# Quantised GELU layer, conditioned attention, gated feed-forward and hypernetwork-generated adapter stages

A Trainium2 kernel in raw Bass, and a series of changes to it. Each change is traced through the code, then its result is given.

The kernel keeps the whole token array in `X` in SBUF and runs a preparation block and four sections, with adapter weights passed from the first section to the last through the DRAM tensor `scratch`. Each section gives every engine it uses its own `body(n, odd)`, which `pipeline` issues in Python for the first and last blocks and inside a `Fori` loop, two blocks per trip, for the rest. Many matrix operands are split into F32R `_hi` and `_lo` parts, which the scalar engine and mostly the pool or vector engine produce, and `three_pass` multiplies them on the tensor engine. Many buffers are double-buffered by the parity of the block or step, and explicit semaphores order the engines, with counts that grow with the block index. In the attention section a block is 256 tokens, that is four sequences of 64, and there are 16 blocks.

## The inputs

The reference program's inputs, by name, type and shape:

~~~text
x: float32 [64, 64, 256]
cond_256: float32 [64, 64]
L0_cond_norm_w: float32 [256, 64]
L0_cond_up_w: float32 [2048, 256]
L0_cond_down_w: float32 [256, 1024]
L1_cond_attn_gamma_w: float32 [256, 64]
L1_cond_attn_beta_w: float32 [256, 64]
L1_cond_W_q: float32 [256, 256]
L1_cond_W_k: float32 [256, 256]
L1_cond_W_v: float32 [256, 256]
L1_cond_W_o: float32 [256, 256]
L1_cond_attn_alpha_w: float32 [256, 64]
L1_cond_ffn_gamma_w: float32 [256, 64]
L1_cond_ffn_beta_w: float32 [256, 64]
L1_cond_gate_w: float32 [1024, 256]
L1_cond_hidden_w: float32 [1024, 256]
L1_cond_out_w: float32 [256, 1024]
L1_cond_out_b: float32 [256]
L1_cond_ffn_alpha_w: float32 [256, 64]
L2_cond_weight: float32 [256]
L2_cond_bias: float32 [256]
L2_cond_lin_w: float32 [256, 64]
L2_cond_lin_b: float32 [256]
L3_cond_Wd: float32 [128, 256]
L3_cond_bd: float32 [128]
L3_cond_Wu: float32 [256, 128]
L3_cond_bu: float32 [256]
L3_cond_Wdd: float32 [32768, 64]
L3_cond_bdd: float32 [32768]
L3_cond_Wdu: float32 [32768, 64]
L3_cond_bdu: float32 [32768]
~~~

## The kernel

This version passes the check below. Parts that the changes do not touch are left out, as marked.

~~~python
from contextlib import ExitStack
import numpy as np
import concourse.bass as bass
from concourse import mybir
F32 = mybir.dt.float32
F32R = mybir.dt.float32r
BF16 = mybir.dt.bfloat16
I32 = mybir.dt.int32
ALU = mybir.AluOpType
ACT = mybir.ActivationFunctionType
AX = mybir.AxisListType
P = 128
NB, L, D = 64, 64, 256
C = 64
FF = 1024
BN = 128
DC = D // P
FC = FF // P
TILES = NB * L // P
HYPER = BN * D
MAGIC = 1.5 * 2.0 ** 23
RSQRT_SEED = float(0x5F3759DF)
SCORE_SCALE = (16 / 256) ** 0.5
C_NORM, C_AG, C_AB, C_AA, C_FG, C_FB, C_FA, C_LIN = range(8)
def wait(eng, sem, value):
    if isinstance(value, int) and value <= 0:
        return
    eng.wait_ge(sem, value)
def exists(index, count):
    return not isinstance(index, int) or 0 <= index < count
def at(index, size=1):
    if isinstance(index, int):
        return slice(index, index + size)
    return bass.ds(index, size)
def pipeline(eng, before, blocks, after, body):
    for n in range(-before, 2):
        body(n, n % 2)
    with eng.Fori(1, blocks // 2 - 1) as pair:
        for odd in range(2):
            body(pair * 2 + odd, odd)
    for n in range(blocks - 2, blocks + after):
        body(n, n % 2)
# ... lines 43 to 47 left out
def build(nc, x, cond_t, cond_w, vectors, masks, w_up, w_down, w_attn, w_ffn, w_hyper, w_base, out):
    scratch = nc.dram_tensor("adapter_weights", (P, HYPER), F32, kind="Internal").ap()
    x_tiles = x.rearrange("(i p) d -> p i d", p=P)
    out_tiles = out.rearrange("(i p) d -> p i d", p=P)
    with ExitStack() as whole:
        def sem(name):
            return whole.enter_context(nc.semaphore(name))
        def sbuf(stack, name, shape, dtype=F32):
            return stack.enter_context(nc.sbuf_tensor(name, shape, dtype))
        def psum(stack, name, shape, dtype=F32):
            return stack.enter_context(nc.psum_tensor(name, shape, dtype))
        X = sbuf(whole, "X", [P, TILES, D])
# ... lines 60 to 64 left out
        CT = sbuf(whole, "CT", [P, 8, DC, NB])
# ... lines 66 to 79 left out
        rsqrt_count = [0]
        def rsqrt_all(dve, source, scale, eps):
            half_i, nh, y = newton[:, 0].bitcast(I32), newton[:, 1], newton[:, 2]
            t = newton[:, 0]
# ... lines 84 to 123 left out
        XG = TILES // 4
        with nc.Block() as block:
            @block.sync
            def _(sp):
                for src, dst in ((cond_t, cond_in), (cond_w, condw_in), (vectors, vec), (masks, mask)):
                    sp.dma_start(dst[:, :], src).then_inc(small_in, 16)
                for g in range(4):
                    cols = slice(g * FF // 2, (g + 1) * FF // 2)
                    sp.dma_start(up_in[:, :, cols], w_up[:, :, cols]).then_inc(up_ld[g], 16)
                sp.wait_ge(s_zero, 1)
                for h in range(2):
                    sp.dma_start(cond2[h * C:(h + 1) * C, h * NB:(h + 1) * NB], cond_t).then_inc(cond2_in, 16)
                sp.dma_start(base_in[:, :, :], w_base).then_inc(base_ld, 16)
            @block.gpsimd
            def _(pool):
                pool.memset(cond2[:, :], 0.0).then_inc(s_zero, 1)
                pool.memset(ident[:, :], 0.0).then_inc(s_ident, 1)
                pool.memset(ones[:, :], 1.0).then_inc(s_ones, 1)
                pool.memset(neg_magic[:, :], -MAGIC).then_inc(s_ones, 1)
                pool.wait_ge(s_ident, 1)
                pool.affine_select(out=ident[:, :], in_=ident[:, :], compare_op=ALU.not_equal, fill=1.0,
                                   base=0, pattern=[[-1, P]], channel_multiplier=1).then_inc(s_ident, 1)
                pool.wait_ge(s_hi, 6)
                pool.tensor_tensor(wb_lo[:, :, :, :].rearrange("p a b c -> p (a b c)"), attn_in[:, :],
                                   wb_hi[:, :, :, :].rearrange("p a b c -> p (a b c)").bitcast(F32), ALU.subtract)
            @block.scalar
            def _(act):
                act.dma_start(down_in[:, :], w_down).then_inc(down_ld, 16)
                for g in range(4):
                    act.dma_start(X[:, g * XG:(g + 1) * XG, :], x_tiles[:, g * XG:(g + 1) * XG, :]).then_inc(x_in[g], 16)
                act.dma_start(attn_in[:, :], w_attn).then_inc(attn_ld, 16)
                act.wait_ge(cond2_in, 32)
                act.activation(hc_hi[:, :], cond2[:, :], ACT.Identity).then_inc(s_hi, 1)
                for g in range(4):
                    cols = slice(g * FF // 2, (g + 1) * FF // 2)
                    act.wait_ge(up_ld[g], 16)
                    act.activation(wa_hi[:, :, cols], up_in[:, :, cols], ACT.Identity).then_inc(s_hi, 1)
                act.wait_ge(s_ct, 1)
                for c in range(DC):
                    act.activation(CT[:, C_LIN, c], ct_ps[:, C_LIN, c], ACT.Tanh, bias=lin_b[:, c:c + 1]).then_inc(s_tanh, 1)
                for i in range(TILES // 2):
                    act.wait_ge(x_in[2 * i // XG], 16)
                    if i:
                        act.wait_ge(s_sq, i)
                    act.activation(square[:, 0], X[:, 2 * i], ACT.Square,
                                   accum_out=sumsq[:, 2 * i:2 * i + 1]).then_inc(s_sq, 1)
                act.wait_ge(attn_ld, 16)
                act.activation(wb_hi[:, :, :, :].rearrange("p a b c -> p (a b c)"), attn_in[:, :],
                               ACT.Identity).then_inc(s_hi, 1)
            @block.tensor
            def _(pe):
                pe.wait_ge(small_in, 64)
                for i in range(8):
                    for c in range(DC):
                        ins = pe.matmul(ct_ps[:, i, c], condw_in[:, i * D + c * P:i * D + (c + 1) * P],
                                        cond_in[:, :], start=True, stop=True)
                ins.then_inc(s_ct, 1)
                pe.wait_ge(s_ones, 2)
                pe.wait_ge(s_abs, 1)
                pe.matmul(mean_ps[:, 0:1], ones[:, :], abs_sum[:, :], start=True, stop=True).then_inc(s_wsum, 1)
# ... lines 184 to 224 left out
        with ExitStack() as s:
# ... lines 226 to 257 left out
            BLOCKS = TILES // 4
            with nc.Block() as block:
                @block.sync
                def _(sp):
                    def load(T, r):
                        wait(sp, hy_lo_made, T - 1)
                        sp.dma_start(hy_in[:, r], w_hyper[:, at(T * 1024, 1024)]).then_inc(hy_ld[r], 16)
                    def body(n, odd):
                        for t in range(4):
                            T = n * 4 + t
                            if exists(T, TILES):
                                load(T, t % 2)
                            if exists(T - 3, TILES):
                                wait(sp, hy_ev_act, T - 2)
                                wait(sp, hy_ev_dve, T - 2)
                                sp.dma_start(scratch[:, at((T - 3) * 1024, 1024)],
                                             hy_out[:, (t + 1) % 2]).then_inc(hy_st[(t + 1) % 2], 16)
                    pipeline(sp, 0, BLOCKS, 1, body)
                    for i in range(2):
                        sp.wait_ge(hy_st[i], 16 * TILES // 2)
                @block.gpsimd
                def _(pool):
                    def body(n, odd):
                        for t in range(4):
                            T = n * 4 + t
                            if exists(T, TILES):
                                pool.wait_ge(hy_hi_made, T + 1)
                                wait(pool, hy_done, 2 * (T - 1))
                                pool.tensor_tensor(hy_lo[:, t % 2], hy_in[:, t % 2], hy_hi[:, t % 2].bitcast(F32),
                                                   ALU.subtract).then_inc(hy_lo_made, 1)
                            if t == 2 and exists(n + 1, BLOCKS):
                                wait(pool, hi_made, n + 2)
                                pool.tensor_tensor(h_lo[:, 1 - odd], h[:, :, :], h_hi[:, 1 - odd].bitcast(F32),
                                                   ALU.subtract).then_inc(lo_made, 1)
                    pipeline(pool, 1, BLOCKS, 0, body)
                @block.scalar
                def _(act):
                    act.activation(warm[:, :], neg_magic[:, :], ACT.Gelu)
                    def body(n, odd):
                        for t in range(4):
                            T = n * 4 + t
                            if exists(T - 2, TILES):
                                wait(act, q_turned, T - 1)
                                wait(act, down_done, T - 3)
                                act.activation(q_t[:, t % 2], tr_ps[:, :, :].rearrange("p a (b c) -> p (a b) c", c=P),
                                               ACT.Identity, bias=neg_magic[:, 0:1]).then_inc(qt_made, 1)
                            if exists(T, TILES):
                                act.wait_ge(up_done, 2 * T + 1)
# ... lines 306 to 309 left out
                                wait(act, hy_lo_made, T - 1)
                                act.activation(hy_hi[:, t % 2], hy_in[:, t % 2], ACT.Identity).then_inc(hy_hi_made, 1)
                                act.wait_ge(up_done, 2 * T + 2)
                                wait(act, prod_done, 2 * T)
                                act.activation(gelu[:, 1], u_ps[:, 3], ACT.Gelu).then_inc(gelu_done, 1)
                            if exists(T - 1, TILES):
# ... lines 316 to 319 left out
                                act.activation(hy_out[:, (t + 1) % 2, 0:512], hy_ps[:, :], ACT.Copy,
                                               scale=0.1).then_inc(hy_ev_act, 1)
                            if t == 2 and exists(n + 1, BLOCKS):
                                wait(act, h_made, n + 2)
                                wait(act, up_done, 8 * n)
                                wait(act, lo_made, n)
                                act.activation(h_hi[:, 1 - odd], h[:, :, :], ACT.Identity).then_inc(hi_made, 1)
                            if exists(T - 3, TILES):
                                wait(act, resid_done, T - 2)
# ... lines 329 to 333 left out
                def _(dve):
                    def body(n, odd):
                        for t in range(4):
                            T = n * 4 + t
# ... lines 338 to 356 left out
                            if exists(T - 2, TILES):
                                wait(dve, down_done, T - 1)
                                dve.scalar_tensor_tensor(out=X[:, at(T - 2)], in0=y_ps[:, 0:D].unsqueeze(1),
                                                         scalar=y_scale[:, (t + 2) % 4:(t + 2) % 4 + 1], in1=X[:, at(T - 2)],
                                                         op0=ALU.mult, op1=ALU.add).then_inc(resid_done, 1)
                            if exists(T, TILES):
                                dve.wait_ge(gelu_done, 2 * T + 2)
# ... lines 364 to 374 left out
                            if exists(T, TILES):
# ... lines 376 to 384 left out
                                dve.tensor_scalar(quant[:, r], prod[:, r], q_inv[:, r:r + 1], MAGIC,
                                                  ALU.mult, ALU.add).then_inc(quant_done, 1)
                    pipeline(dve, 1, BLOCKS, 1, body)
                @block.tensor
                def _(pe):
# ... lines 390 to 402 left out
                    def hyper(T, t, half):
                        if half == 0:
                            wait(pe, hy_lo_made, T + 1)
                            wait(pe, hy_ev_dve, T)
                        else:
                            wait(pe, hy_ev_act, T + 1)
                        cols = slice(half * 512, half * 512 + 512)
                        three_pass(pe, hy_ps[:, :], (hc_hi[:, :], hc_lo[:, :]),
                                   (hy_hi[:, t % 2, cols], hy_lo[:, t % 2, cols]), True, True).then_inc(hy_done, 1)
                    def body(n, odd):
                        for t in range(4):
                            T = n * 4 + t
# ... lines 415 to 433 left out
                            if exists(T - 1, TILES):
                                wait(pe, quant_done, T)
                                wait(pe, qt_made, T - 1)
                                wait(pe, h_made, n + (2 if t >= 1 else 1)) if not isinstance(n, int) else \
                                    wait(pe, h_made, min(BLOCKS, n + (2 if t >= 1 else 1)))
                                for f in range(FC):
                                    ins = pe.transpose(tr_ps[:, f // 4, (f % 4) * P:(f % 4 + 1) * P],
                                                       quant[:, (t + 1) % 2, f * P:(f + 1) * P], ident[:, :])
                                ins.then_inc(q_turned, 1)
                                hyper(T - 1, t + 1, 1)
                    pipeline(pe, 1, BLOCKS, 1, body)
        scope_a.close()
        scope_bc = ExitStack()
        wc_hi = sbuf(scope_bc, "wc_hi", [P, 6 * FF], F32R)
        wc_lo = sbuf(scope_bc, "wc_lo", [P, 6 * FF], F32R)
        with ExitStack() as s:
            TOK = 256
            SEQ = TOK // L
            BLOCKS = NB // SEQ
            xn = sbuf(s, "b_xn", [P, 2, D])
            h = sbuf(s, "b_h", [P, DC, TOK])
            h_hi = sbuf(s, "b_h_hi", [P, 2, DC, TOK], F32R)
            h_lo = sbuf(s, "b_h_lo", [P, 2, DC, TOK], F32R)
            q_hi = sbuf(s, "b_q_hi", [P, 2, DC * SEQ, 2, L], F32R)
            q_lo = sbuf(s, "b_q_lo", [P, 2, DC * SEQ, 2, L], F32R)
            k_hi = sbuf(s, "b_k_hi", [P, DC * SEQ, L], F32R)
            k_lo = sbuf(s, "b_k_lo", [P, DC * SEQ, L], F32R)
            km_hi = sbuf(s, "b_km_hi", [P, 2, DC * SEQ, 4, L], F32R)
            km_lo = sbuf(s, "b_km_lo", [P, 2, DC * SEQ, 4, L], F32R)
            v_raw = sbuf(s, "b_v_raw", [P, 2, D])
# ... lines 464 to 474 left out
            PIECE = 6 * FF // BLOCKS
# ... lines 476 to 482 left out
            O_SUMS = slice(0, 4 * 34)
            O_TURN = slice(256, 384)
# ... lines 485 to 488 left out
            km_hi_made, km_lo_made, v_made = sem("b_km_hi_made"), sem("b_km_lo_made"), sem("b_v_made")
            score_done, max_done, shift_done, exp_done = sem("b_score_done"), sem("b_max_done"), sem("b_shift_done"), sem("b_exp_done")
            p_turned, pt_made, pv_done, recip_done, on_made = (
                sem("b_p_turned"), sem("b_pt_made"), sem("b_pv_done"), sem("b_recip_done"), sem("b_on_made"))
            o_turned, o_hi_made, o_lo_made = sem("b_o_turned"), sem("b_o_hi_made"), sem("b_o_lo_made")
            proj_done, yt_made, y_turned, resid_done, sq_done = (
                sem("b_proj_done"), sem("b_yt_made"), sem("b_y_turned"), sem("b_resid_done"), sem("b_sq_done"))
            v_init, wc_made_hi, wc_made_lo = sem("b_v_init"), sem("b_wc_hi"), sem("b_wc_lo")
            wc_ld = [sem(f"b_wc_ld{i}") for i in range(2)]
            v_in = [sem(f"b_v_in{i}") for i in range(2)]
            with nc.Block() as block:
                @block.sync
                def _(sp):
                    sp.wait_ge(v_init, 3)
                    def body(n, odd):
                        if exists(n, BLOCKS):
                            wait(sp, wc_made_lo, n - 1)
                            sp.dma_start(wc_in[:, odd], w_ffn[:, at(n * PIECE, PIECE)]).then_inc(wc_ld[odd], 16)
                        if exists(n + 1, BLOCKS):
                            wait(sp, pv_done, 4 * n)
                            for two in range(2):
                                wait(sp, v_made, 2 * n + 3 + two)
                                for i in range(2):
                                    for j in range(2):
                                        sp.dma_start(v_bd[j * L:(j + 1) * L, 1 - odd, 2 * two + i, j, 0:16].rearrange("p a b -> p (a b)"),
                                                     v_raw[i * L:(i + 1) * L, two, j * P:(j + 1) * P]).then_inc(v_in[two], 16)
                    pipeline(sp, 1, BLOCKS, 0, body)
                @block.gpsimd
                def _(pool):
                    pool.memset(v_bd[:, :, :, :, :, :].rearrange("p a b c d e -> p (a b c d e)"), 0.0).then_inc(v_init, 1)
                    pool.wait_ge(v_init, 1)
                    for j in range(2):
                        pool.memset(v_bd[j * L:(j + 1) * L, :, :, j, 16].rearrange("p a b c -> p (a b) c"), 1.0).then_inc(v_init, 1)
                    pool.wait_ge(v_init, 3)
                    def body(n, odd):
                        for b in range(SEQ):
                            if b == 3 and exists(n + 2, BLOCKS):
                                wait(pool, hi_made, n + 3)
                                pool.tensor_tensor(h_lo[:, odd], h[:, :, :], h_hi[:, odd].bitcast(F32),
                                                   ALU.subtract).then_inc(lo_made, 1)
                        if exists(n, BLOCKS):
                            wait(pool, wc_made_hi, n + 1)
                            pool.tensor_tensor(wc_lo[:, at(n * PIECE, PIECE)], wc_in[:, odd],
                                               wc_hi[:, at(n * PIECE, PIECE)].bitcast(F32), ALU.subtract).then_inc(wc_made_lo, 1)
                    pipeline(pool, 2, BLOCKS, 0, body)
                @block.scalar
                def _(act):
                    act.activation(warm[:, :], ident[:, 0:1], ACT.Exp)
                    def body(n, odd):
                        for b in range(SEQ):
                            B = n * SEQ + b
                            if exists(B - 3, NB):
                                m_odd = odd if b == 3 else 1 - odd
                                col = slice(((b + 1) % 4) * L, ((b + 1) % 4) * L + L)
                                wait(act, o_turned, B - 2)
                                if b == 3:
                                    wait(act, proj_done, n - 1)
                                act.activation(o_hi[:, m_odd, :, col], o_ps[:, O_TURN].rearrange("p (a l) -> p a l", l=L),
                                               ACT.Identity).then_inc(o_hi_made, 1)
                            if exists(B - 1, NB):
                                wait(act, p_turned, B)
                                wait(act, pv_done, B - 2)
                                act.activation(prob_t[:, (b + 1) % 2].rearrange("p a b -> p (a b)"), pt_ps[:, :],
                                               ACT.Identity).then_inc(pt_made, 1)
                            if exists(B, NB):
                                wait(act, shift_done, B + 1)
                                wait(act, p_turned, B - 1)
                                act.activation(prob[:, b % 2], shifted[:, b % 2].rearrange("p a b -> p (a b)"),
                                               ACT.Exp).then_inc(exp_done, 1)
                            if b == 0 and exists(n + 1, BLOCKS):
                                wait(act, q_done, n + 2)
                                wait(act, score_done, 4 * n)
                                for half in range(2):
                                    ins = act.activation(q_hi[:, 1 - odd, :, half], g_ps[0][:, :].rearrange("p (a t) -> p a t", t=L),
                                                         ACT.Identity, scale=mask[:, 4 + half:5 + half])
                                ins.then_inc(q_hi_made, 1)
                            if b == 1 and exists(n + 1, BLOCKS):
                                wait(act, k_done, n + 2)
                                wait(act, km_hi_made, n + 1)
                                wait(act, km_lo_made, n + 1)
                                act.activation(k_hi[:, :, :].rearrange("p a b -> p (a b)"), g_ps[1][:, :], ACT.Identity).then_inc(k_hi_made, 1)
                                wait(act, k_hi_made, n + 2)
                                wait(act, score_done, 4 * n)
                                for j in range(4):
                                    ins = act.activation(km_hi[:, 1 - odd, :, j], k_hi[:, :, :].bitcast(F32), ACT.Identity,
                                                         scale=mask[:, j:j + 1])
                                ins.then_inc(km_hi_made, 1)
                            if b >= 2 and exists(n + 1, BLOCKS):
                                wait(act, v_done, 2 * n + b + 1)
                                wait(act, v_in[b % 2], 64 * (n + 1))
                                act.activation(v_raw[:, b % 2], g_ps[b % 2][:, 0:D], ACT.Identity).then_inc(v_made, 1)
                            if b == 3 and exists(n + 2, BLOCKS):
                                wait(act, h_made, n + 3)
                                wait(act, v_done, 2 * n + 2)
                                wait(act, lo_made, n + 1)
                                act.activation(h_hi[:, odd], h[:, :, :], ACT.Identity).then_inc(hi_made, 1)
                            if b == 1 and exists(n, BLOCKS):
                                wait(act, wc_ld[odd], ((n - odd) // 2 + 1) * 16)
                                act.activation(wc_hi[:, at(n * PIECE, PIECE)], wc_in[:, odd], ACT.Identity).then_inc(wc_made_hi, 1)
                            if b == 2 and exists(n - 2, BLOCKS):
                                wait(act, resid_done, n - 1)
                                wait(act, sq_done, n - 2)
                                for i in range(2):
                                    ins = act.activation(sq[:, i], X[:, at((n - 2) * 2 + i)], ACT.Square,
                                                         accum_out=sumsq[:, at((n - 2) * 2 + i)])
                                ins.then_inc(sq_done, 1)
                    pipeline(act, 2, BLOCKS, 2, body)
                @block.vector
                def _(dve):
                    rsqrt_all(dve, sumsq[:, :], 1.0 / D, 1e-6)
                    def body(n, odd):
                        for b in range(SEQ):
                            B = n * SEQ + b
# ... lines 602 to 607 left out
                            if exists(B, NB):
                                wait(dve, score_done, B + 1)
                                scores = s_ps[b % 2][:, :].rearrange("p (a l) -> p a l", l=L)
                                wait(dve, shift_done, B)
# ... lines 612 to 638 left out
                            if b == 1 and exists(n + 1, BLOCKS):
                                wait(dve, k_hi_made, n + 2)
                                wait(dve, km_lo_made, n + 1)
                                dve.tensor_tensor(k_lo[:, :, :].rearrange("p a b -> p (a b)"), g_ps[1][:, :],
                                                  k_hi[:, :, :].rearrange("p a b -> p (a b)").bitcast(F32), ALU.subtract).then_inc(k_lo_made, 1)
                                wait(dve, k_lo_made, n + 2)
                                for j in range(4):
# ... lines 646 to 648 left out
                            if b == 2 and exists(n + 2, BLOCKS):
# ... lines 650 to 656 left out
                                dve.tensor_tensor(h4, h4, CT[:, C_AB, :, seqs].unsqueeze(3).to_broadcast([P, DC, SEQ, L]),
                                                  ALU.add).then_inc(h_made, 1)
                            if b == 2 and exists(n - 1, BLOCKS):
                                wait(dve, proj_done, n)
# ... lines 661 to 665 left out
                            if b == 3 and exists(n - 1, BLOCKS):
                                wait(dve, y_turned, n)
                                xs = X[:, at((n - 1) * 2, 2)]
                                dve.tensor_tensor(xs, tr_ps[:, :].rearrange("p (i d) -> p i d", d=D), xs, ALU.add).then_inc(resid_done, 1)
                    pipeline(dve, 2, BLOCKS, 1, body)
                @block.tensor
                def _(pe):
# ... lines 673 to 685 left out
                    def body(n, odd):
                        for b in range(SEQ):
                            B = n * SEQ + b
                            if exists(B, NB):
                                if b == 0:
                                    wait(pe, q_lo_made, n + 1)
                                    wait(pe, km_hi_made, n + 1)
                                    wait(pe, km_lo_made, n + 1)
                                wait(pe, shift_done, B - 1)
                                for c in range(DC):
                                    ins = three_pass(pe, s_ps[b % 2][:, c * 256:(c + 1) * 256],
                                                     [m[:, odd, c * SEQ + b].rearrange("p a b -> p (a b)") for m in (q_hi, q_lo)],
                                                     [m[:, odd, c * SEQ + b] for m in (km_hi, km_lo)], True, True)
                                ins.then_inc(score_done, 1)
                            if exists(B - 2, NB):
                                wait(pe, pt_made, B - 1)
# ... lines 702 to 751 left out
                            if exists(B - 2, NB):
                                wait(pe, on_made, B - 1)
                                pe.transpose(o_ps[:, O_TURN], o_norm[:, b % 2].rearrange("p a b -> p (a b)"), ident[:, :]).then_inc(o_turned, 1)
                            if b == 3 and exists(n - 1, BLOCKS):
                                wait(pe, yt_made, n)
                                if exists(n + 2, BLOCKS):
                                    wait(pe, h_made, n + 3)
                                for i in range(2):
                                    for c in range(DC):
                                        ins = pe.transpose(tr_ps[:, i * D + c * P:i * D + (c + 1) * P], y_t[:, c, i * P:(i + 1) * P], ident[:, :])
                                ins.then_inc(y_turned, 1)
                    pipeline(pe, 2, BLOCKS, 1, body)
        wg = [w[:, 0:2 * FF].rearrange("p (c f) -> p c f", c=DC) for w in (wc_hi, wc_lo)]
        wh = [w[:, 2 * FF:4 * FF].rearrange("p (c f) -> p c f", c=DC) for w in (wc_hi, wc_lo)]
        wo = [w[:, 4 * FF:6 * FF].rearrange("p (f d) -> p f d", d=D) for w in (wc_hi, wc_lo)]
        with ExitStack() as s:
            TOK = 512
            SEQ = TOK // L
            BLOCKS = NB // SEQ
            STEPS = BLOCKS * FC
            xn = sbuf(s, "c_xn", [P, 4, D])
            h = sbuf(s, "c_h", [P, DC, TOK])
            h_hi = sbuf(s, "c_h_hi", [P, 2, DC, TOK], F32R)
            h_lo = sbuf(s, "c_h_lo", [P, 2, DC, TOK], F32R)
            silu = sbuf(s, "c_silu", [P, 2, TOK])
# ... lines 777 to 788 left out
            with nc.Block() as block:
                @block.gpsimd
                def _(pool):
                    def body(n, odd):
                        if exists(n + 1, BLOCKS):
                            wait(pool, hi_made, n + 2)
                            pool.tensor_tensor(h_lo[:, 1 - odd], h[:, :, :], h_hi[:, 1 - odd].bitcast(F32),
                                               ALU.subtract).then_inc(lo_made, 1)
                    pipeline(pool, 1, BLOCKS, 0, body)
                @block.scalar
                def _(act):
                    act.activation(warm[:, :], ident[:, 0:1], ACT.Silu)
                    def body(n, odd):
                        for m in range(FC):
                            M = n * FC + m
                            if exists(M, STEPS):
                                wait(act, up_done, M + 1)
                                wait(act, prod_done, M - 1)
                                act.activation(silu[:, m % 2], u_ps[:, 2 * (m % 2)], ACT.Silu).then_inc(silu_done, 1)
                            if exists(M - 1, STEPS):
                                wait(act, prod_done, M)
                                wait(act, down_done, M - 4)
                                act.activation(act_hi[:, (m + 3) % 4], act_f[:, (m + 1) % 2], ACT.Identity).then_inc(act_hi_made, 1)
                            if m == 3 and exists(n + 1, BLOCKS):
                                wait(act, h_made, n + 2)
                                wait(act, up_done, FC * n)
                                wait(act, lo_made, n)
                                act.activation(h_hi[:, 1 - odd], h[:, :, :], ACT.Identity).then_inc(hi_made, 1)
                    pipeline(act, 1, BLOCKS, 1, body)
                @block.vector
                def _(dve):
                    rsqrt_all(dve, sumsq[:, :], 1.0 / D, 1e-6)
                    def body(n, odd):
                        for m in range(FC):
                            M = n * FC + m
# ... lines 824 to 838 left out
                            if m == 2 and exists(n + 1, BLOCKS):
# ... lines 840 to 846 left out
                                dve.tensor_tensor(h4, h4, CT[:, C_FB, :, seqs].unsqueeze(3).to_broadcast([P, DC, SEQ, L]),
                                                  ALU.add).then_inc(h_made, 1)
                            if m == 1 and exists(n - 1, BLOCKS):
                                wait(dve, down_done, FC * n)
# ... lines 851 to 857 left out
                            if m == 4 and exists(n - 1, BLOCKS):
                                wait(dve, y_turned, n)
                                xs = X[:, at((n - 1) * 4, 4)]
                                dve.tensor_tensor(xs, tr_ps[:, :, :].rearrange("p a (i d) -> p (a i) d", d=D), xs, ALU.add).then_inc(resid_done, 1)
                            if m == 5 and exists(n - 1, BLOCKS):
                                wait(dve, resid_done, n)
# ... lines 864 to 868 left out
                def _(pe):
                    def body(n, odd):
                        for m in range(FC):
                            M = n * FC + m
# ... lines 873 to 883 left out
                            if exists(M - 2, STEPS):
# ... lines 885 to 888 left out
                                for o in range(DC):
                                    ins = three_pass(pe, y_ps[:, o], (wo[0][:, f, o * P:(o + 1) * P], wo[1][:, f, o * P:(o + 1) * P]),
                                                     (act_hi[:, (m + 2) % 4], act_lo[:, (m + 2) % 4]), f == 0, f == FC - 1)
                                ins.then_inc(down_done, 1)
# ... lines 893 to 898 left out
                                ins.then_inc(norm_turned, 1)
                            if m == 3 and exists(n - 1, BLOCKS):
                                wait(pe, yt_made, n)
                                if exists(n + 1, BLOCKS):
                                    wait(pe, h_made, n + 2)
                                for i in range(4):
                                    for c in range(DC):
                                        ins = pe.transpose(tr_ps[:, i // 2, (i % 2) * D + c * P:(i % 2) * D + (c + 1) * P],
                                                           y_t[:, c, i * P:(i + 1) * P], ident[:, :])
                                ins.then_inc(y_turned, 1)
                    pipeline(pe, 1, BLOCKS, 1, body)
        scope_bc.close()
        with ExitStack() as s:
            TOK = 512
            SEQ = TOK // L
            BLOCKS = NB // SEQ
            xn = sbuf(s, "d_xn", [P, 4, D])
            x_t = sbuf(s, "d_x_t", [P, 2, DC, TOK])
            wd = sbuf(s, "d_wd", [P, 2, SEQ, D])
            wu = sbuf(s, "d_wu", [P, 2, SEQ, D])
            down = sbuf(s, "d_down", [P, 2, TOK])
            y_t = sbuf(s, "d_y_t", [P, DC, TOK])
            result = sbuf(s, "d_result", [P, 2, 4, D])
            tr_ps = psum(s, "d_tr_ps", [P, DC, 512])
            dn_ps = psum(s, "d_dn_ps", [P, 512])
# ... lines 924 to 931 left out
            with nc.Block() as block:
                @block.sync
                def _(sp):
                    def body(n, odd):
                        if exists(n, BLOCKS):
                            wait(sp, down_done, n - 1)
                            for b in range(SEQ):
                                sp.dma_start(wd[:, odd, b].rearrange("p (c f) -> p c f", c=DC),
                                             scratch[at(n * SEQ + b), :].rearrange("a (c p f) -> (a p) c f", c=DC, p=P)).then_inc(w_ld[odd], 16)
                            wait(sp, up_done, n - 1)
                            sp.dma_start(wu[:, odd], scratch[at(NB + n * SEQ, SEQ), :].rearrange("b (p f) -> p b f", p=P)).then_inc(w_ld[odd], 16)
                        if exists(n - 2, BLOCKS):
                            wait(sp, res_made, n - 1)
                            sp.dma_start(out_tiles[:, at((n - 2) * 4, 4), :], result[:, odd]).then_inc(stored[odd], 16)
                    pipeline(sp, 0, BLOCKS, 2, body)
                    for i in range(2):
                        sp.wait_ge(stored[i], 16 * BLOCKS // 2)
                LOADS = (SEQ + 1) * 16
                @block.gpsimd
                def _(pool):
                    def body(n, odd):
                        if exists(n, BLOCKS):
                            wait(pool, w_ld[odd], ((n - odd) // 2 + 1 if isinstance(n, int) else (n - odd) // 2 + 1) * LOADS)
                            pool.tensor_tensor(wu[:, odd], wu[:, odd], base[:, 1].unsqueeze(1).to_broadcast([P, SEQ, D]),
                                               ALU.add).then_inc(wu_made, 1)
                    pipeline(pool, 0, BLOCKS, 0, body)
                @block.scalar
                def _(act):
                    def body(n, odd):
                        if exists(n, BLOCKS):
                            wait(act, down_done, n + 1)
                            wait(act, up_done, n - 1)
                            act.activation(down[:, odd], dn_ps[:, :], ACT.Relu, bias=b_down).then_inc(relu_done, 1)
                        if exists(n - 1, BLOCKS):
                            wait(act, y_turned, n)
                            if exists(n - 3, BLOCKS):
                                act.wait_ge(stored[1 - odd], ((n - 1 - (1 - odd)) // 2) * 16)
                            act.activation(result[:, 1 - odd], out_ps[:, :, :].rearrange("p a (i d) -> p (a i) d", d=D),
                                           ACT.Copy).then_inc(res_made, 1)
                    pipeline(act, 0, BLOCKS, 1, body)
                @block.vector
                def _(dve):
# ... lines 974 to 986 left out
                    def body(n, odd):
                        if exists(n + 1, BLOCKS):
# ... lines 989 to 996 left out
                            dve.tensor_tensor(wd[:, nxt], wd[:, nxt], base[:, 0].unsqueeze(1).to_broadcast([P, SEQ, D]),
                                              ALU.add).then_inc(wd_made, 1)
                            wait(dve, norm_turned, n + 2)
                            wait(dve, yt_made, n)
# ... lines 1001 to 1041 left out
                                    ins = pe.matmul(up_ps[(q % 2) * 64:(q % 2 + 1) * 64, q // 2, b * L:(b + 1) * L],
                                                    wu[:, odd, b, q * 64:(q + 1) * 64], down[:, odd, b * L:(b + 1) * L],
                                                    start=True, stop=True)
                            ins.then_inc(up_done, 1)
                            wait(pe, yt_made, n + 1)
                            wait(pe, res_made, n)
                            for i in range(4):
                                for c in range(DC):
                                    ins = pe.transpose(out_ps[:, i // 2, (i % 2) * D + c * P:(i % 2) * D + (c + 1) * P],
                                                       y_t[:, c, i * P:(i + 1) * P], ident[:, :])
                            ins.then_inc(y_turned, 1)
                    pipeline(pe, 1, BLOCKS, 0, body)
def kernel(**inputs):
    import concourse.bacc as bacc
    from concourse.bass_utils import run_bass_kernel_spmd
    def chunked(w_t):
        return w_t.reshape(-1, P, w_t.shape[1]).transpose(1, 0, 2)
    i = {k: np.asarray(v) for k, v in inputs.items()}
    cond_w = np.concatenate([i["L0_cond_norm_w"], i["L1_cond_attn_gamma_w"], i["L1_cond_attn_beta_w"],
                             i["L1_cond_attn_alpha_w"], i["L1_cond_ffn_gamma_w"], i["L1_cond_ffn_beta_w"],
                             i["L1_cond_ffn_alpha_w"], i["L2_cond_lin_w"]]).T
    vectors = np.concatenate([i["L1_cond_out_b"].reshape(DC, P), i["L2_cond_weight"].reshape(DC, P),
                              i["L2_cond_bias"].reshape(DC, P), i["L2_cond_lin_b"].reshape(DC, P),
                              i["L3_cond_bu"].reshape(DC, P), i["L3_cond_bd"].reshape(1, P)]).T
    row = np.arange(P)
    masks = np.stack([(row % 64) // 16 == j for j in range(4)]
                     + [(row // 64 == half) * SCORE_SCALE for half in range(2)], 1).astype(np.float32)
    wo = i["L1_cond_W_o"].T.reshape(2, 2, 64, D).transpose(1, 0, 2, 3).reshape(2, P, D).transpose(1, 0, 2)
    wv = i["L1_cond_W_v"].T.reshape(D, 8, 2, 16).transpose(0, 2, 3, 1).reshape(D, D)
    w_attn = np.stack([chunked(w) for w in (i["L1_cond_W_q"].T, i["L1_cond_W_k"].T, wv)] + [wo], 1)
    w_ffn = np.concatenate([chunked(i["L1_cond_gate_w"].T).reshape(P, -1), chunked(i["L1_cond_hidden_w"].T).reshape(P, -1),
                            chunked(i["L1_cond_out_w"].T).reshape(P, -1)], 1)
    w_hyper = np.concatenate([i["L3_cond_Wdd"].reshape(BN, D, C).transpose(2, 1, 0).reshape(C, HYPER),
                              i["L3_cond_Wdu"].reshape(D, BN, C).transpose(2, 1, 0).reshape(C, HYPER)])
    w_base = np.stack([chunked(i["L3_cond_Wd"].T).reshape(P, D), chunked(i["L3_cond_bdd"].reshape(BN, D).T).reshape(P, D),
                       i["L3_cond_Wu"].T, i["L3_cond_bdu"].reshape(D, BN).T], 1)
    arrays = {
        "x": i["x"].reshape(NB * L, D), "cond_t": i["cond_256"].T, "cond_w": cond_w, "vectors": vectors,
        "masks": masks, "w_up": chunked(i["L0_cond_up_w"].T), "w_down": chunked(i["L0_cond_down_w"].T).reshape(P, -1),
        "w_attn": w_attn.reshape(P, -1), "w_ffn": w_ffn, "w_hyper": w_hyper, "w_base": w_base,
    }
    arrays = {k: np.ascontiguousarray(a) for k, a in arrays.items()}
    nc = bacc.Bacc("TRN2", target_bir_lowering=False, num_devices=1)
    args = [nc.dram_tensor(k, a.shape, mybir.dt.from_np(a.dtype), kind="ExternalInput").ap() for k, a in arrays.items()]
    out = nc.dram_tensor("out", (NB * L, D), F32, kind="ExternalOutput").ap()
    build(nc, *args, out)
    result = run_bass_kernel_spmd(nc, [arrays], core_ids=[0])
    return result.results[0]["out"].reshape(NB, L, D)
~~~

## The check

Each version is built for the chip and then run in the instruction-level simulator with its race detector on. The run must end, and the outputs must be finite and agree with the reference within bounds. A version can fail by a data race (a PSUM bank conflict among them), a semaphore race, a deadlock, NaN or inf, wrong values, a read of memory that it has not written, or a refusal by the build. The simulator fills memory that was never written with NaN and refuses most reads of bytes that still belong to an earlier tile.

## Change 1, to the kernel above

~~~diff
--- before.py
+++ after.py
@@ -443,6 +443,8 @@
                                 hyper(T - 1, t + 1, 1)
                     pipeline(pe, 1, BLOCKS, 1, body)
         scope_a.close()
+        if DEBUG == "A":
+            return return_after_a(nc, X, out_tiles, whole)
         scope_bc = ExitStack()
         wc_hi = sbuf(scope_bc, "wc_hi", [P, 6 * FF], F32R)
         wc_lo = sbuf(scope_bc, "wc_lo", [P, 6 * FF], F32R)
@@ -526,6 +528,13 @@
                                 wait(pool, hi_made, n + 3)
                                 pool.tensor_tensor(h_lo[:, odd], h[:, :, :], h_hi[:, odd].bitcast(F32),
                                                    ALU.subtract).then_inc(lo_made, 1)
+                            if b == 1 and exists(n + 1, BLOCKS):
+                                wait(pool, k_hi_made, n + 2)
+                                wait(pool, score_done, 4 * n)
+                                for j in range(4):
+                                    ins = pool.tensor_scalar(km_hi[:, 1 - odd, :, j], k_hi[:, :, :].bitcast(F32),
+                                                             mask[:, j:j + 1], 0.0, ALU.mult, ALU.add)
+                                ins.then_inc(km_hi_made, 1)
                         if exists(n, BLOCKS):
                             wait(pool, wc_made_hi, n + 1)
                             pool.tensor_tensor(wc_lo[:, at(n * PIECE, PIECE)], wc_in[:, odd],
@@ -567,12 +576,6 @@
                                 wait(act, km_hi_made, n + 1)
                                 wait(act, km_lo_made, n + 1)
                                 act.activation(k_hi[:, :, :].rearrange("p a b -> p (a b)"), g_ps[1][:, :], ACT.Identity).then_inc(k_hi_made, 1)
-                                wait(act, k_hi_made, n + 2)
-                                wait(act, score_done, 4 * n)
-                                for j in range(4):
-                                    ins = act.activation(km_hi[:, 1 - odd, :, j], k_hi[:, :, :].bitcast(F32), ACT.Identity,
-                                                         scale=mask[:, j:j + 1])
-                                ins.then_inc(km_hi_made, 1)
                             if b >= 2 and exists(n + 1, BLOCKS):
                                 wait(act, v_done, 2 * n + b + 1)
                                 wait(act, v_in[b % 2], 64 * (n + 1))
@@ -761,6 +764,9 @@
                                         ins = pe.transpose(tr_ps[:, i * D + c * P:i * D + (c + 1) * P], y_t[:, c, i * P:(i + 1) * P], ident[:, :])
                                 ins.then_inc(y_turned, 1)
                     pipeline(pe, 2, BLOCKS, 1, body)
+        if DEBUG == "B":
+            scope_bc.close()
+            return return_after_a(nc, X, out_tiles, whole)
         wg = [w[:, 0:2 * FF].rearrange("p (c f) -> p c f", c=DC) for w in (wc_hi, wc_lo)]
         wh = [w[:, 2 * FF:4 * FF].rearrange("p (c f) -> p c f", c=DC) for w in (wc_hi, wc_lo)]
         wo = [w[:, 4 * FF:6 * FF].rearrange("p (f d) -> p f d", d=D) for w in (wc_hi, wc_lo)]
@@ -908,6 +914,8 @@
                                 ins.then_inc(y_turned, 1)
                     pipeline(pe, 1, BLOCKS, 1, body)
         scope_bc.close()
+        if DEBUG == "C":
+            return return_after_a(nc, X, out_tiles, whole)
         with ExitStack() as s:
             TOK = 512
             SEQ = TOK // L
@@ -1051,6 +1059,14 @@
                                                        y_t[:, c, i * P:(i + 1) * P], ident[:, :])
                             ins.then_inc(y_turned, 1)
                     pipeline(pe, 1, BLOCKS, 0, body)
+DEBUG = ""
+def return_after_a(nc, X, out_tiles, whole):
+    done = whole.enter_context(nc.semaphore("dbg_done"))
+    with nc.Block() as block:
+        @block.sync
+        def _(sp):
+            sp.dma_start(out_tiles, X[:, :, :]).then_inc(done, 16)
+            sp.wait_ge(done, 16)
 def kernel(**inputs):
     import concourse.bacc as bacc
     from concourse.bass_utils import run_bass_kernel_spmd
~~~

The change moves the masked `km_hi` writes from four scalar-engine activations to four `pool.tensor_scalar` calls and adds early returns selected by `DEBUG`, which is set to an empty string. Two things are to be checked: whether the pool engine's reads of `mask` are ordered after the load that fills it, and whether the waits on `k_hi_made`, `score_done` and `km_hi_made` order every access to `k_hi` and `km_hi` across engines without a cycle.

The load of `mask` is one of four transfers that each end in `.then_inc(small_in, 16)`. The tensor engine starts with `pe.wait_ge(small_in, 64)` and then raises `s_ct`. The scalar engine passes `act.wait_ge(s_ct, 1)` before its sixth `s_hi` increment, and the pool engine passes `pool.wait_ge(s_hi, 6)` in that first block. Its later reads of `mask[:, j:j + 1]` therefore follow the load.

In body n the scalar engine's activation raises `k_hi_made` to n + 2, which the pool engine awaits. The scores of block n - 1, the last reader of slot `1 - odd`, end at count 4n, which it awaits on `score_done`. The fourth `tensor_scalar` raises `km_hi_made` to n + 2. In body n + 1 the scalar engine awaits that value before overwriting `k_hi`, and the tensor engine awaits it before reading the new slot. The vector engine's read of `k_hi` keeps its old guards: its own wait on `k_hi_made` and the scalar engine's wait on `km_lo_made`.

In body n the `k_hi` write needs `km_hi_made` at n + 1, made in the pool engine's body n - 1. The chain falls by one body each step and ends at n = -1, where `wait` skips 0 and -4, so no circle forms. With `DEBUG` empty, no return is taken.

Verdict: it passes the check.

Result: the version passed the check.

## Change 2, on top of change 1

This one passes the check and is taken as given; a later change starts from it.

~~~diff
--- before.py
+++ after.py
@@ -528,13 +528,6 @@
                                 wait(pool, hi_made, n + 3)
                                 pool.tensor_tensor(h_lo[:, odd], h[:, :, :], h_hi[:, odd].bitcast(F32),
                                                    ALU.subtract).then_inc(lo_made, 1)
-                            if b == 1 and exists(n + 1, BLOCKS):
-                                wait(pool, k_hi_made, n + 2)
-                                wait(pool, score_done, 4 * n)
-                                for j in range(4):
-                                    ins = pool.tensor_scalar(km_hi[:, 1 - odd, :, j], k_hi[:, :, :].bitcast(F32),
-                                                             mask[:, j:j + 1], 0.0, ALU.mult, ALU.add)
-                                ins.then_inc(km_hi_made, 1)
                         if exists(n, BLOCKS):
                             wait(pool, wc_made_hi, n + 1)
                             pool.tensor_tensor(wc_lo[:, at(n * PIECE, PIECE)], wc_in[:, odd],
@@ -576,6 +569,12 @@
                                 wait(act, km_hi_made, n + 1)
                                 wait(act, km_lo_made, n + 1)
                                 act.activation(k_hi[:, :, :].rearrange("p a b -> p (a b)"), g_ps[1][:, :], ACT.Identity).then_inc(k_hi_made, 1)
+                                wait(act, k_hi_made, n + 2)
+                                wait(act, score_done, 4 * n)
+                                for j in range(4):
+                                    ins = act.activation(km_hi[:, 1 - odd, :, j], k_hi[:, :, :].bitcast(F32), ACT.Identity,
+                                                         scale=mask[:, j:j + 1])
+                                ins.then_inc(km_hi_made, 1)
                             if b >= 2 and exists(n + 1, BLOCKS):
                                 wait(act, v_done, 2 * n + b + 1)
                                 wait(act, v_in[b % 2], 64 * (n + 1))
~~~

## Change 3, on top of change 1

~~~diff
--- before.py
+++ after.py
@@ -521,7 +521,6 @@
                     pool.wait_ge(v_init, 1)
                     for j in range(2):
                         pool.memset(v_bd[j * L:(j + 1) * L, :, :, j, 16].rearrange("p a b c -> p (a b) c"), 1.0).then_inc(v_init, 1)
-                    pool.wait_ge(v_init, 3)
                     def body(n, odd):
                         for b in range(SEQ):
                             if b == 3 and exists(n + 2, BLOCKS):
@@ -531,6 +530,7 @@
                             if b == 1 and exists(n + 1, BLOCKS):
                                 wait(pool, k_hi_made, n + 2)
                                 wait(pool, score_done, 4 * n)
+                                pool.wait_ge(small_in, 64)
                                 for j in range(4):
                                     ins = pool.tensor_scalar(km_hi[:, 1 - odd, :, j], k_hi[:, :, :].bitcast(F32),
                                                              mask[:, j:j + 1], 0.0, ALU.mult, ALU.add)
~~~

The change deletes the pool engine's `v_init` wait for 3 before its loop and adds a `small_in` wait for 64 before each group of `km_hi` writes. Two things are to be checked: whether every access to `v_bd` after the memsets is still ordered behind them by some other wait, and whether `small_in` at 64 guarantees that `mask` has landed before the pool engine reads it.

The sync engine, which fills `v_bd` by DMA, still begins with `sp.wait_ge(v_init, 3)`, and three memsets raise `v_init` by one each, so its transfers stay behind them. `small_in` rises by 16 for each of four loads, `mask` among them, so 64 is their full sum. Neither place breaks.

The deleted wait also stood between two pool instructions. The memset for j = 1 covers `v_bd[j * L:(j + 1) * L, ...]`, partitions 64 to 127. The shares are dealt from the start partition, so Q7 core 0 writes partitions 64 to 79 and core 4 has no share.

The next pool instruction comes in body n = -2 at b = 3: the subtraction into `h_lo[:, odd]` on 128 partitions, where core 4 writes partitions 64 to 79. The wait in front of it, `wait(pool, hi_made, n + 3)`, counts the scalar engine's `h_hi` activation, not the memset. The GPSIMD Engine Reference of the Trainium skill states that consecutive pool instructions are no barrier between cores. Cores 0 and 4 can therefore write the same sixteen partitions at once, which is a data race.

Verdict: it fails with a data race.

Result: the version failed with a data race.

~~~text
RaceCondition: Serialization hazard (Pool instruction with Q7 core 0 writing SBUF partitions 64-79 then Pool instruction with Q7 core 4 writing SBUF partitions 64-79): the earlier instruction is Pool instruction #54 and engine Pool is only synchronized with Pool instructions through #52 when the current instruction issues; two Q7 cores both reading, or both writing, the same 16 SBUF partitions at the same time can corrupt data and hang the Pool engine (seen on trn2 hardware). Make the Pool engine wait for the earlier instruction's completion before it issues the current one.
Earlier instruction:
I-3781 :  PL Memset out=[dt.float32@b_v_bd_set+139528:[[2176, 64], [272, 8], [1, 8]]] mode=Const constant=1065353216  update:S[b_v_init]++1
Current instruction:
[cut]
~~~

## Change 4, on top of change 2

~~~diff
--- before.py
+++ after.py
@@ -1082,8 +1082,7 @@
     masks = np.stack([(row % 64) // 16 == j for j in range(4)]
                      + [(row // 64 == half) * SCORE_SCALE for half in range(2)], 1).astype(np.float32)
     wo = i["L1_cond_W_o"].T.reshape(2, 2, 64, D).transpose(1, 0, 2, 3).reshape(2, P, D).transpose(1, 0, 2)
-    wv = i["L1_cond_W_v"].T.reshape(D, 8, 2, 16).transpose(0, 2, 3, 1).reshape(D, D)
-    w_attn = np.stack([chunked(w) for w in (i["L1_cond_W_q"].T, i["L1_cond_W_k"].T, wv)] + [wo], 1)
+    w_attn = np.stack([chunked(i[f"L1_cond_W_{k}"].T) for k in "qkv"] + [wo], 1)
     w_ffn = np.concatenate([chunked(i["L1_cond_gate_w"].T).reshape(P, -1), chunked(i["L1_cond_hidden_w"].T).reshape(P, -1),
                             chunked(i["L1_cond_out_w"].T).reshape(P, -1)], 1)
     w_hyper = np.concatenate([i["L3_cond_Wdd"].reshape(BN, D, C).transpose(2, 1, 0).reshape(C, HYPER),
~~~

The change drops the column reordering of `L1_cond_W_v` on the host, so `w_attn` is stacked from the plain transposed q, k and v weights plus `wo`. Two things are to be checked: whether the column order of `v_raw` matches the layout into which the DMAs to `v_bd` unpack it, and whether the head order of the attention output matches the row order of `wo`.

The DMAs take 128 columns of `v_raw` for each j into `v_bd[..., 2 * two + i, j, 0:16].rearrange("p a b -> p (a b)")`. With a of size 16, b has size 8, and column 128j + 8a + b lands in entry (a, b) of half j. The memset puts 1.0 into row 16 for every b, the column that sums the probabilities. One pair (j, b) is therefore one head: rows 0 to 15 are its features, and 2 times 8 pairs give 16 heads.

The plain transposed weight orders its columns as 16 · head + feature. For j = 0 and b = 0, rows 0 to 15 then hold columns 0, 8, 16 up to 120, two features from each of heads 0 to 7. One head's probabilities weight the values of eight heads.

`wo` is unchanged: its reshape puts row 128c + 64a + r of the transposed `L1_cond_W_o` at partition 64c + r of half a, so every run of 16 rows belongs to one head in feature order. The attention output holds mostly other heads' features at those positions. The weights for q and k and the ones rows are untouched, so the result is finite but wrong.

Verdict: it gives wrong values.

Result: the version gave wrong values.

~~~text
output 0 (64, 64, 256): relative error 9.578e-01 (under 2e-2 is asked for); farthest at (32, 41, 104): 10.165131568908691 for -9.051702499389648
~~~
